# A change to a kernel

A Trainium2 kernel in raw Bass. Each change is traced through the code before it is run; then its result is given, and at the end why.

## The inputs

From the reference program:

~~~python
kernel_name = 'mk_gnn_preln_d4_gnn_r32_772ee2'
~~~

The reference program's inputs, by name, type and shape:

~~~text
x: float32 [3125, 96]
src: int32 [53125]
dst: int32 [53125]
edge_attr_4: float32 [53125, 4]
L0_gnn_W_in: float32 [96, 96]
L0_gnn_b_in: float32 [96]
L0_gnn_gcn_W: float32 [3, 96, 96]
L0_gnn_gcn_b: float32 [3, 96]
L0_gnn_W_out: float32 [96, 96]
L0_gnn_b_out: float32 [96]
L1_gnn_W_node: float32 [96, 96]
L1_gnn_b_node: float32 [96]
L1_gnn_g_node: float32 [96]
L1_gnn_beta_node: float32 [96]
L1_gnn_W_edge: float32 [4, 96]
L1_gnn_b_edge: float32 [96]
L1_gnn_g_edge: float32 [96]
L1_gnn_beta_edge: float32 [96]
L1_gnn_W_msg: float32 [288, 96]
L1_gnn_b_msg: float32 [96]
L1_gnn_g_msg: float32 [96]
L1_gnn_beta_msg: float32 [96]
L2_gnn_W: float32 [96, 96]
L2_gnn_att_src: float32 [96]
L2_gnn_att_dst: float32 [96]
L2_gnn_bias: float32 [96]
L3_gnn_Wl: float32 [96, 96]
L3_gnn_bl: float32 [96]
L3_gnn_Wr: float32 [96, 96]
L3_gnn_gamma: float32 [96]
L3_gnn_beta: float32 [96]
~~~

## The kernel

This version passes the check below. Parts that the changes do not touch are left out, as marked.

~~~python
import concourse.bass as bass
import numpy as np
from concourse import mybir
from contextlib import ExitStack
DT = mybir.dt
ALU = mybir.AluOpType
ACT = mybir.ActivationFunctionType
AX = mybir.AxisListType
N, E, D, DE = 3125, 53125, 96, 4
# ... lines 10 to 27 stand in the diff
LN_EPS = 1e-5
BN_EPS = 1e-5
LOGIT_BOUND = 40.0
# ... lines 31 to 33 left out
def build_program(nc, x, dst_tiles, src_tiles, dst_lanes, dst_runs, src_runs, edge_attr_T, weights_T,
                  weights_msg_edge, edge_W, edge_cols, bias_rows, out):
    fp32, fp16, bf16, i32, i16, u32 = DT.float32, DT.float16, DT.bfloat16, DT.int32, DT.int16, DT.uint32
    ctx = ExitStack()
    with ctx:
        def sb(name, shape, dt):
            return ctx.enter_context(nc.sbuf_tensor(name, shape, dt))
        def sem(name):
            return ctx.enter_context(nc.semaphore(name))
        def carver(region):
            at = [0]
            def take(lanes, words):
                piece = region[0:lanes, at[0]:at[0] + words]
                at[0] += words
                assert at[0] <= region.shape[1], at[0]
                return piece
            return take
        P_dram = nc.dram_tensor("src_part", [N, D], fp32).ap()
        Q_dram = nc.dram_tensor("dst_part", [N, D], fp32).ap()
        F_dram = nc.dram_tensor("dst_part_at_first_edge", [E, D], fp32).ap()
        S_dram = nc.dram_tensor("running_sums", [E, D], fp32).ap()
        F_runs = F_dram.rearrange("(p j) c -> p j c", p=P)
        S_runs = S_dram.rearrange("(p j) c -> p j c", p=P)
        CT = sb("counts_T", [P, B, NPAD], fp16)
        CT_words = CT[:, :, :].rearrange("p b n -> p (b n)").bitcast(fp32)
        NWORDS = B * NPAD // 2
# ... lines 60 to 72 stand in the diff
        upto_pos = sb("edges_upto", [P, 2, B], fp32)
        dinv = sb("dinv", [P, B], fp32)
        lnm = sb("lnm", [P, B], fp32)
        lnv = sb("lnv", [P, B], fp32)
        row_of = sb("row_of", [P, 2, B], i32)
        bn_rows = sb("bn_rows", [P, 2, D], fp32)
# ... lines 79 to 85 stand in the diff
        cols = take(RR, 3 * RC).rearrange("p (r c) -> p r c", r=3)
        e_dst = take(RR, RC * P).bitcast(i32)
        e_src = take(RR, RC * P).bitcast(i32)
        f_q, f_r = take(RR, RC * P), take(RR, RC * P)
        sel = take(RR, RC * S // 2).bitcast(fp16).rearrange("p (c s) -> p c s", c=RC)
        sel_a = take(RR, S // 2).bitcast(fp16)
        tq = take(RR, 4 * RC * P // 2 ).bitcast(fp16).rearrange("p (q c i) -> p q c i", q=4, c=RC)
# ... lines 93 to 104 stand in the diff
        run_ring = take(P, 2 * T).bitcast(i32).rearrange("p (r t) -> p r t", r=2)
# ... lines 106 to 117 stand in the diff
        RE = take(D, 2 * G * P).rearrange("p (s w) -> p s w", s=2)
        squares = take(P, G * P)
        SO, Dr = (take(P, 2 * G * D).rearrange("p (s k c) -> p s k c", s=2, k=G) for _ in range(2))
        same = take(P, T)
# ... lines 122 to 135 left out
        take = carver(AR)
        HS = take(P, B * (D + 1)).rearrange("p (b c) -> p b c", b=B)
# ... lines 138 to 150 left out
        H = AR[0:P, 0:2400].rearrange("p (b c) -> p b c", c=D)
        SPL = AR[0:P, 2400:4800].bitcast(fp16).rearrange("p (s b c) -> p s b c", s=2, c=D)
        take = carver(AR[:, 4800:6000])
        top_spread = take(P, P)
# ... lines 155 to 160 stand in the diff
        PS = ctx.enter_context(nc.psum_tensor("PS", [128, 4096], fp32))
        PT = [PS[:, 1024 * k:1024 * k + 640].rearrange("p (k c) -> p k c", c=128) for k in range(2)]
        PO = [PS[:, 2048 + 1024 * k:2048 + 1024 * k + 640].rearrange("p (k c) -> p k c", c=128) for k in range(2)]
# ... lines 164 to 170 stand in the diff
        att_w = sem("att_w")
        ends_ready, ends_psum = sem("ends_ready"), sem("ends_psum")
        att_added, att_bounded = sem("att_added"), sem("att_bounded")
        max_step, acc_T, diag_ready, row_psum = (
            sem("max_step"), sem("acc_T"), sem("diag_ready"), sem("row_psum"))
        att_cols, bend_done, exp_done, w_done, att_psum = (
# ... lines 177 to 185 stand in the diff
        ld_d = [sem(f"ld_d{k}") for k in range(2)]
        st_s = [sem(f"st_s{k}") for k in range(2)]
        rows_here = [sem(f"rows_here{k}") for k in range(4)]
        pq_ready, p_stored, q_stored, q_first, d_scattered = (
            sem("pq_ready"), sem("p_stored"), sem("q_stored"), sem("q_first"), sem("d_scattered"))
        pre_psum, pre_relu, src_in, z_ready, q_step, s_step, y_done, sq_done, sq_summed, rpart_psum = (
            sem("pre_psum"), sem("pre_relu"), sem("src_in"), sem("z_ready"), sem("q_step"), sem("s_step"), sem("y_done"),
# ... lines 193 to 195 left out
        def reach(eng, s, v):
            if not isinstance(v, int) or v > 0:
                eng.wait_ge(s, v)
# ... lines 199 to 208 left out
        def before(it, c, end=NCH):
            return not isinstance(it, int) or 4 * it + c < end
        def src_blocks(eng, body, last=True):
            for i in range(5):
                body(i, i)
            with eng.Fori(0, (B - 5) // 10 - (not last)) as it:
                for j in range(5, 15):
                    body(it * 10 + j, j % 10)
            if not last:
# ... lines 218 to 232 stand in the diff
        split_ready, agg_psum, agg_sbuf = sem("split_ready"), sem("agg_psum"), sem("agg_sbuf")
        var_ready, std_ready = sem("var_ready"), sem("std_ready")
        y_ready, bn_sum = sem("y_ready"), sem("bn_sum")
        tb_ones = sem("tb_ones")
        out_ready, stored = sem("out_ready"), sem("stored")
        block = ctx.enter_context(nc.Block())
        @block.sync
        def _(sp):
# ... lines 241 to 246 left out
            for k in range(8):
                sp.dma_start(WT[0:D, k, :], weights_T[k]).then_inc(ld_w, 16)
            sp.dma_start(WT[D:D + 1, :, :], bias_rows[0:8].rearrange("(o k) c -> o k c", o=1)).then_inc(ld_w, 16)
            sp.wait_ge(runs_below, 1)
            sp.dma_start(X[:, :, :], x.rearrange("(b p) c -> p b c", p=P)).then_inc(ld_x, 16)
            for k, row in enumerate((11, 12, 13, 4)):
# ... lines 253 to 267 stand in the diff
            sp.dma_start(WT[D:D + 1, 0:3, :], bias_rows[8:11].rearrange("(o k) c -> o k c", o=1)).then_inc(ld_w, 16)
            for k in range(4):
                sp.dma_start(ROWS[:, k, :], bias_rows[14 + k:15 + k, :].to_broadcast([P, D])).then_inc(ld_p, 16)
# ... lines 271 to 275 left out
            def load_idx(it, c):
                slot, used = ring(it, c, 4)
# ... lines 278 to 286 left out
            def load_attr_and_dst(it, c):
                slot, i = c % 2, it * 4 + c
# ... lines 289 to 315 left out
            for k in range(2):
                sp.dma_start(ROWS[:, k, :], bias_rows[21 + k:22 + k, :].to_broadcast([P, D])).then_inc(ld_p, 16)
            for g in range(NG):
                sp.wait_ge(out_ready, g + 1)
                sp.dma_start(out.rearrange("(b p) c -> p b c", p=P)[:, G * g:G * g + G, :], X[:, G * g:G * g + G, :]
                             ).then_inc(stored, 16)
# ... lines 322 to 328 stand in the diff
                      allow_small_or_imprecise_dtypes=True).then_inc(pool_consts, 1)
# ... lines 330 to 344 stand in the diff
                    if n >= 2:
                        pool.wait_ge(runs_counted, n - 1)
                    pool.indirect_dma_start(out=run_ring[:, n % 2, :], out_offset=None, in_=dst_runs,
# ... lines 348 to 354 stand in the diff
                                        ).then_inc(d_scattered, 16)
            pool.wait_ge(q_stored, 16)
            pool.wait_ge(q_step, 1)
            pool.indirect_dma_start(out=QB[:, 0, 0, :], out_offset=None, in_=Q_dram,
                                    in_offset=bass.IndirectOffsetOnAxis(ap=dst_first[:, :].bitcast(u32), axis=0)).then_inc(q_first, 16)
# ... lines 360 to 389 left out
        def _(dve):
            chain = [0]
            def link(ins):
                chain[0] += 1
                ins.then_inc(dve_chain, 1)
                dve.wait_ge(dve_chain, chain[0])
            def floor_div(out, in_, d):
                link(dve.tensor_scalar(out, in_, 1.0 / d, 0.5 / d - 0.5, ALU.mult, ALU.add))
                link(dve.tensor_scalar(out, out, ROUND, ROUND, ALU.add, ALU.subtract))
            r_w0, r_w1, r_d, r_z, r_cum, r_o, r_next, r_v = (rows[:, k, :] for k in range(8))
            dve.wait_ge(ld_rows, 32)
            floor_div(r_w0, rows_i[:, 0, :], W)
            floor_div(r_w1, rows_i[:, 1, :], W)
# ... lines 403 to 409 stand in the diff
            link(dve.tensor_copy(r_next[:, 0:T - 1], r_o[:, 1:T]))
            dve.tensor_tensor(r_v, r_w0, r_o, ALU.subtract).then_inc(step_rows, 1)
            dve.wait_ge(ld_edges, 48)
            floor_div(f_q, e_src, P)
# ... lines 414 to 434 left out
            HALF = S // 2
            dve.wait_ge(step_tables, 1)
            for h in range(2):
                s = slice(h * HALF, (h + 1) * HALF)
                ps = [PS[0:P, (4 * h + q) * 512:(4 * h + q) * 512 + HALF] for q in range(4)]
                link(dve.tensor_copy(keyL[:, s], ps[0]))
# ... lines 441 to 487 stand in the diff
            def over_blocks(v, nb=B):
                return v.unsqueeze(2).to_broadcast([P, nb, D])
            def over_nodes(v, nb=B):
                return v.to_broadcast([P, nb, D])
            def rsqrt(v):
                n_chain[0] += 1
                dve.wait_ge(std_ready, n_chain[0])
                link(dve.reciprocal(v, v))
# ... lines 496 to 539 left out
            def split(scale, scaled_first):
                reach(dve, agg_psum, len(PB) * n_split[0])
                n_split[0] += 1
                for k in range(len(PB)):
# ... lines 544 to 546 left out
                    dve.scalar_tensor_tensor(SPL[:, 1, bl, :], v, scale, SPL[:, 0, bl, :], ALU.mult, ALU.subtract
                                             ).then_inc(split_ready, 1)
            def summed_products(use):
                for k in range(len(PB)):
                    bl, nb = blocks_of(k)
                    dve.wait_ge(prod_psum, n_prod[0] + 1)
# ... lines 553 to 576 stand in the diff
            layer_norm()
            def to_h(bl, ps, g):
# ... lines 579 to 583 left out
            for l in range(3):
# ... lines 585 to 588 left out
                def conv(k, bl, nb, ps):
# ... lines 590 to 593 left out
                    if k == len(PB) - 1 and l == 2:
                        ins.then_inc(h_ready, 1)
                    else:
                        link(ins)
# ... lines 598 to 609 stand in the diff
            n_bn = [0]
            def sum_nodes(v, row):
                dve.tensor_reduce(row, v.rearrange("p b c -> p c b"), AX.X, ALU.add).then_inc(y_ready, 1)
                n_bn[0] += 1
                dve.wait_ge(bn_sum, n_bn[0])
            def batch_norm(v, square, gamma, beta, use, then=None):
                mean, scale = bn_rows[:, 0:1, :], bn_rows[:, 1:2, :]
# ... lines 617 to 861 left out
            batch_norm(H, Y, ROWS[:, 0:1, :], ROWS[:, 1:2, :],
                       use=lambda bl: dve.scalar_tensor_tensor(X[:, bl, :], H[:, bl, :], 0.0, X[:, bl, :], ALU.max, ALU.add
                                                               ).then_inc(out_ready, 1))
# ... lines 865 to 871 stand in the diff
                                     start=True, stop=True)
            last.then_inc(step_cols, 1)
            pe.wait_ge(tile_tables, 1)
            HALF = S // 2
            for h in range(2):
                for q in range(4):
                    for c in range(RC):
                        last = pe.matmul(PS[0:P, (4 * h + q) * 512:(4 * h + q) * 512 + HALF], tq[:, q, c, :],
                                         sel[:, c, h * HALF:(h + 1) * HALF], start=(c == 0), stop=(c == RC - 1))
            last.then_inc(step_tables, 1)
            pe.wait_ge(runs_below, 1)
            pe.wait_ge(step_tables_used, 1)
            for q in range(2):
                for b in range(B):
# ... lines 886 to 913 stand in the diff
                pe.wait_ge(prod_used, n_prod[0]) if n_prod[0] else None
                for g in range(NG):
# ... lines 916 to 920 left out
                    for k in range(G):
                        last = pe.transpose(PT[n_t[0] % 2][0:D, k, 0:P], H[:, g * G + k, :], ident[:, :])
# ... lines 923 to 925 left out
            def products(w, rows_in, more=None):
                for g in range(NG):
                    if n_prod[0] >= 2:
                        pe.wait_ge(prod_used, n_prod[0] - 1)
                    for k in range(G):
                        n0 = (g * G + k) * P
                        last = pe.matmul(PO[n_prod[0] % 2][0:P, k, 0:D], TB[0:rows_in, n0:n0 + P], WT[0:rows_in, w, :],
                                         start=True, stop=True)
                        if more is not None:
# ... lines 935 to 941 stand in the diff
                    n0, nn = PB[k]
                    for s in range(2):
                        last = pe.matmul(PS[0:D, 512 * (k % 4):512 * (k % 4) + nn],
                                         SPL[:, s, b, :] if isinstance(b, int) else SPL[:, s, bass.ds(b, 1), :].rearrange("p o c -> p (o c)"),
                                         CT[:, b, n0:n0 + nn] if isinstance(b, int) else CT[:, bass.ds(b, 1), n0:n0 + nn].rearrange("p o n -> p (o n)"),
                                         start=first and s == 0, stop=final and s == 1)
                    return last
                def product(k):
                    n0, nn = PB[k]
                    pe.wait_ge(agg_sbuf, done + k + 1)
                    reach(pe, prod_used, n_prod[0] - 1)
                    for c in range(nn // P):
                        last = pe.matmul(PO[n_prod[0] % 2][0:P, c, 0:D], TB[0:D, n0 + c * P:n0 + (c + 1) * P], WT[0:D, w, :],
                                         start=True, stop=True)
                    last.then_inc(prod_psum, 1)
# ... lines 957 to 981 stand in the diff
            for l in range(3):
                pe.wait_ge(top_ready, l + 1)
# ... lines 984 to 992 stand in the diff
            products(6, D)
            products(5, D + 1)
# ... lines 995 to 1002 left out
            def pre(it, c):
# ... lines 1004 to 1006 left out
                for k in range(G):
                    last = pe.matmul(psE[:, k, :], eW[:, :], ea[:, slot, k * P:(k + 1) * P], start=True, stop=True)
                last.then_inc(pre_psum, 1)
            def edge_step(it, c):
# ... lines 1011 to 1013 left out
                for k in range(G):
                    last = pe.matmul(psR[c % 2][:, k, :], RE[:, c % 2, k * P:(k + 1) * P], W3[:, :], start=True, stop=True)
# ... lines 1016 to 1024 left out
            for g in range(NG):
# ... lines 1026 to 1028 left out
                for k in range(G):
                    last = pe.matmul(PO[n_prod[0] % 2][0:P, k, 0:D], tail_hot[g * G + k], SO[:, 0, G - 1, :], start=True, stop=True)
# ... lines 1031 to 1054 left out
            for k, (n0, nn) in enumerate(DST):
                nc_ = nn // P
                reach(pe, ox_ready, k - 1)
                def weighted(i, slot):
# ... lines 1059 to 1064 left out
                    for c in range(nc_):
                        last = pe.matmul(PSO[k % 2][:, c, 0:D + 1], att[:, slot % 5, c * P:(c + 1) * P],
# ... lines 1067 to 1071 left out
                for c in range(nc_):
                    last = pe.matmul(PSO[k % 2][:, c, 0:D + 1], att[:, (B - 1) % 5, c * P:(c + 1) * P], HS[:, B - 1, :],
# ... lines 1074 to 1080 left out
        def _(act):
            n_t, n_prod, n_agg, n_var = [0], [0], [0], [0]
            def root(v):
                n_var[0] += 1
                act.wait_ge(var_ready, n_var[0])
                act.activation(v, v, ACT.Sqrt).then_inc(std_ready, 1)
            def transposes():
                if n_prod[0]:
                    act.wait_ge(prod_psum, n_prod[0])
                for g in range(NG):
                    act.wait_ge(hT_psum, n_t[0] + 1)
                    act.activation(TB[0:D, g * G * P:(g + 1) * G * P].rearrange("p (k n) -> p k n", k=G),
                                   PT[n_t[0] % 2][0:D, :, 0:P], ACT.Copy).then_inc(hT_sbuf, 1)
# ... lines 1094 to 1164 stand in the diff
            root(lnv[:, :])
            transposes()
# ... lines 1167 to 1230 left out
    zeros = np.zeros(D, np.float32)
# ... lines 1232 to 1234 left out
    rows = [i["L0_gnn_b_in"], zeros, zeros, zeros, i["L0_gnn_b_out"], i["L1_gnn_b_node"], zeros, i["L1_gnn_b_msg"],
            zeros, i["L3_gnn_bl"], zeros, *i[gcn + "b"],
            *(i["L1_gnn_" + k] for k in ("g_node", "beta_node", "g_msg", "beta_msg")),
            *(i["L2_gnn_" + k] for k in ("att_src", "att_dst", "bias")), i["L3_gnn_gamma"], i["L3_gnn_beta"]]
# ... lines 1239 to 1255 left out
~~~

## The check

Each version is built for the chip and then run in the instruction-level simulator with its race detector on. The run must end, and the outputs must be finite and agree with the reference within bounds. A version can fail by a data race, a semaphore race, a deadlock, NaN or inf, wrong values, a read of memory that it has not written, or a refusal by the build. The simulator fills memory that was never written with NaN and refuses most reads of bytes that still belong to an earlier tile.

## Change 1, to the kernel above

~~~diff
--- before.py
+++ after.py
@@ -10,18 +10,22 @@
 P = 125
 B = N // P
 T = E // P
-W = 10
+W = 20
 NWIN = -(-N // W)
-NPAD = NWIN * W
+NPAD = N + 1
 U = 8
 S = -(-(T + NWIN - 1) // U) * U
-RING = 4
-AHEAD = 3
-SPAD = S + AHEAD
+SLOTS = 6
+HOTS = 6
+PER_WAIT = 4
 RC, RR = 5, T // 5
 ROUND = 12582912.0
 G = 5
 NG = B // G
+ST = 500
+NST = -(-E // ST)
+UNITS = 3 * 7 * B
+STAT_AT = {i * UNITS // NST: i for i in range(NST)}
 PB = [(b * 500, min(500, N - b * 500)) for b in range(7)]
 DST = PB[-1:] + PB[:-1]
 NCH = T // G
@@ -60,13 +64,11 @@
         CT_own = [CT[:, :, :].rearrange("p b n -> p (b n)")[:, 0:(B - 1) * (NPAD + P)].rearrange("p (b w) -> p b w", b=B - 1)[:, :, 0:P],
                   CT[:, B - 1:B, (B - 1) * P:B * P]]
         SETUP = 12600
-        POOL_ZEROS, DVE_ZEROS = 5600, 4400
         X = sb("X", [P, B, D], fp32)
         AR = sb("arena", [128, 9125], fp32)
         ident = sb("ident", [P, P], fp32)
         identb = sb("identb", [P, P], bf16)
         ones = sb("ones", [P, P], fp32)
-        iota_w = sb("iota_w", [P, B * W], i16)
         WT = sb("weights", [D + 1, 8, D], fp32)
         ROWS = sb("node_row_params", [P, 4, D], fp32)
         node_id = sb("node_id", [P, B], fp32)
@@ -79,7 +81,7 @@
         W3 = sb("W3", [D, D], fp32)
         eW = sb("eW", [DE + 1, D], fp32)
         ecols = sb("ecols", [D, 6], fp32)
-        tcol = iota_w[0:D, :].bitcast(fp32)[:, 0:D + 1]
+        esum = sb("esum", [D, 2, NST], fp32)
         take = carver(CT_words[:, NWORDS - SETUP:NWORDS])
         rows = take(1, 8 * T).rearrange("p (r t) -> p r t", r=8)
         rows_i = take(1, 2 * T).bitcast(i32).rearrange("p (r t) -> p r t", r=2)
@@ -93,12 +95,13 @@
         wrow = take(P, S)
         trow = take(P, S)
         take = carver(AR)
-        keyL = take(P, SPAD)
-        keyR = take(P, SPAD)
+        keyL = take(P, S)
+        keyR = take(P, S)
         onehotL = take(P, U * 64).bitcast(bf16).rearrange("p (r k) -> p r k", r=U)[:, :, 0:P]
-        dist = take(P, U * 64).bitcast(bf16).rearrange("p (r k) -> p r k", r=U)[:, :, 0:P]
-        onehotR = take(P, 4 * B * W // 2).bitcast(fp16).rearrange("p (r k) -> p r k", r=4)
-        win_addr = take(1, S).bitcast(i32)
+        onehotR = take(P, U * B * W // 2).bitcast(fp16).rearrange("p (r k) -> p r k", r=U)
+        slot_at = take(1, S).bitcast(i32)
+        slot_wait = take(1, S // PER_WAIT).bitcast(i32)
+        steps_upto = take(1, 2 * P).bitcast(i32)
         iota_s = take(P, S // 2).bitcast(i16)
         below_words = take(P, 3126)
         below = below_words.bitcast(bf16).rearrange("p (q n) -> p q n", q=2)
@@ -106,12 +109,11 @@
         node_edge, counted = take(P, 2 * B), take(P, 2 * B)
         run_last = take(P, 1).bitcast(i32)
         ones_b = take(P, 1).bitcast(bf16)[:, 0:1]
-        zeros = take(P, G * D)
-        esum = take(D, 2 * NCH).rearrange("p (q i) -> p q i", q=2)
-        take = carver(below_words)
-        attr = take(DE + 1, G * P)
-        feat = take(D, G * P)
-        feat_sq = take(D, G * P)
+        zeros = below_words[:, 0:G * D]
+        wlast, wdiv = below_words[0:1, 0:S], below_words[0:1, S:2 * S]
+        wsign = [below_words[0:P, 2 * S:3 * S], below_words[0:P, 4 * S:5 * S]]
+        iota_w = below_words[:, 3 * S:3 * S + B * W // 2].bitcast(i16)
+        upto_col = counted[:, 2 * B - 2:2 * B]
         iota_n = X[:, :, :].rearrange("p b c -> p (b c)").bitcast(i16)[:, 0:3126]
         take = carver(AR)
         ea = take(DE + 1, 2 * G * P).rearrange("p (s w) -> p s w", s=2)
@@ -155,6 +157,9 @@
         maxima = take(P, len(PB))
         top, half_scale, unscale = take(P, 1), take(P, 1), take(P, 1)
         dinv_unscaled = take(P, B)
+        spare = take(P, 2 * ST)
+        attr = spare[0:DE + 1, :].rearrange("p (s w) -> p s w", s=2)
+        tcol = spare[0:D, 0:D + 1]
         Y = AR[0:P, 2400:4800].rearrange("p (b c) -> p b c", c=D)
         TB = AR[0:D + 1, 6000:9125]
         TMP = [AR[0:P, 6000 + n0:6000 + n0 + nn // P * D].rearrange("p (b c) -> p b c", c=D) for n0, nn in PB]
@@ -164,7 +169,8 @@
         psR = [PS[0:P, 1024 * k:1024 * k + 640].rearrange("p (k c) -> p k c", c=128)[:, :, 0:D] for k in (1, 2)]
         psE = PT[0][0:D, :, 0:P]
         msg_sq = PS[0:P, 3072:3072 + G * D]
-        psF = PS[0:D, 2048:2688].rearrange("p (k c) -> p k c", c=128)[:, :, 0:P]
+        psF = [PS[0:D, 512 * k:512 * k + ST] for k in (5, 7)]
+        slots = [PS[0:P, 512 * k:512 * k + B * W] for k in range(SLOTS)]
         PSA = PS[0:P, 1024:1536].rearrange("p (c n) -> p c n", c=4)
         att_rows = [[PS[0:P, 512 * (3 + 2 * k + r):512 * (3 + 2 * k + r) + 512] for r in range(2)] for k in range(2)]
         PSO = [PS[0:P, 512 * k:512 * k + 512].rearrange("p (c n) -> p c n", c=4) for k in range(2)]
@@ -177,9 +183,11 @@
             sem("att_cols"), sem("bend_done"), sem("exp_done"), sem("w_done"), sem("att_psum"))
         turns = sem("turns")
         ox_ready, tanh_done = sem("ox_ready"), sem("tanh_done")
-        d_zero, zeros_set = sem("d_zero"), sem("zeros_set")
-        attr_ones, ld_attr, sq_read, sq_total = sem("attr_ones"), sem("ld_attr"), sem("sq_read"), sem("sq_total")
-        ea_ones, stat_pre, feat_free, stat_sums = sem("ea_ones"), sem("stat_pre"), sem("feat_free"), sem("stat_sums")
+        d_zero = [sem(f"d_zero{k}") for k in range(5)]
+        zeros_set = sem("zeros_set")
+        attr_ones, sq_read, sq_total = sem("attr_ones"), sem("sq_read"), sem("sq_total")
+        ld_attr = [sem(f"ld_attr{k}") for k in range(2)]
+        ea_ones, stat_pre, feat_here, stat_sums = sem("ea_ones"), sem("stat_pre"), sem("feat_here"), sem("stat_sums")
         edge_shift, edge_const, edge_const_psum, ld_e = sem("edge_shift"), sem("edge_const"), sem("edge_const_psum"), sem("ld_e")
         ld_ea = [sem(f"ld_ea{k}") for k in range(2)]
         ld_idx = [sem(f"ld_idx{k}") for k in range(4)]
@@ -218,15 +226,15 @@
                 for i in range(B - 10, B - 1):
                     body(i, i % 10)
         ld_edges, ld_rows, ld_w, ld_x, ld_p = sem("ld_edges"), sem("ld_rows"), sem("ld_w"), sem("ld_x"), sem("ld_p")
-        pool_consts, counts_zero = sem("pool_consts"), sem("counts_zero")
+        pool_consts = sem("pool_consts")
         dve_chain = sem("dve_chain")
         step_rows, step_cols, tile_tables, step_tables, step_tables_used = (
             sem("step_rows"), sem("step_cols"), sem("tile_tables"), sem("step_tables"), sem("step_tables_used"))
         runs_below, runs_below_sum, run_rows_known, runs_counted = (
             sem("runs_below"), sem("runs_below_sum"), sem("run_rows_known"), sem("runs_counted"))
         run_rows_here = [sem(f"run_rows_here{k}") for k in range(2)]
-        left_dist, left_hot = sem("left_dist"), sem("left_hot")
-        onehots, step_counts, counts_added = sem("onehots"), sem("step_counts"), sem("counts_added")
+        upto_cols, win_tables, win_iota, hots_zero = sem("upto_cols"), sem("win_tables"), sem("win_iota"), sem("hots_zero")
+        onehots, step_counts, window_out, slot_free = sem("onehots"), sem("step_counts"), sem("window_out"), sem("slot_free")
         h_ready, hT_psum, hT_sbuf = sem("h_ready"), sem("hT_psum"), sem("hT_sbuf")
         prod_psum, prod_used = sem("prod_psum"), sem("prod_used")
         top_ready = sem("top_ready")
@@ -253,15 +261,15 @@
                 sp.dma_start(ROWS[:, k, :], bias_rows[row:row + 1, :].to_broadcast([P, D])).then_inc(ld_p, 16)
             for dram, tile in ((edge_W, eW[:, :]), (edge_cols, ecols[:, 0:2]), (weights_msg_edge, W3[:, :])):
                 sp.dma_start(tile, dram).then_inc(ld_e, 16)
+            sp.wait_ge(zeros_set, 1)
+            for i in range(NCH):
+                reach(sp, d_zero[i % 5], 16 * (i // 5))
+                sp.dma_start(F_runs[:, i * G:i * G + G, :], zeros.rearrange("p (k c) -> p k c", k=G)).then_inc(d_zero[i % 5], 16)
             sp.wait_ge(attr_ones, 1)
-            sp.wait_ge(zeros_set, 1)
-            def load_attr(i):
-                sp.dma_start(attr[0:DE, :], edge_attr_T[:, bass.ds(i * (G * P), G * P)]).then_inc(ld_attr, 16)
-                sp.dma_start(F_runs[:, bass.ds(i * G, G), :], zeros.rearrange("p (k c) -> p k c", k=G)).then_inc(d_zero, 16)
-            load_attr(0)
-            with sp.Fori(1, NCH) as i:
-                sp.wait_ge(stat_pre, i)
-                load_attr(i)
+            for i in range(NST):
+                n = min(ST, E - i * ST)
+                reach(sp, stat_pre, i - 1)
+                sp.dma_start(attr[0:DE, i % 2, 0:n], edge_attr_T[:, i * ST:i * ST + n]).then_inc(ld_attr[i % 2], 16)
             sp.wait_ge(layer_done, 1)
             for k in range(3):
                 sp.dma_start(WT[0:D, k, :], weights_T[8 + k]).then_inc(ld_w, 16)
@@ -322,7 +330,6 @@
             sp.wait_ge(stored, 16 * NG)
         @block.gpsimd
         def _(pool):
-            pool.iota(iota_w[:, :], pattern=[[1, B * W]], base=0, channel_multiplier=0).then_inc(pool_consts, 1)
             pool.iota(iota_s, pattern=[[1, S]], base=0, channel_multiplier=0).then_inc(pool_consts, 1)
             pool.iota(iota_n, pattern=[[1, 3126]], base=0, channel_multiplier=0).then_inc(pool_consts, 1)
             pool.iota(node_id[:, :], pattern=[[P, B]], base=0, channel_multiplier=1,
@@ -330,15 +337,18 @@
             pool.memset(ident[:, :], 0.0).then_inc(pool_consts, 1)
             pool.memset(ones[:, :], 1.0).then_inc(pool_consts, 1)
             pool.memset(ones_b, 1.0).then_inc(pool_consts, 1)
-            pool.wait_ge(pool_consts, 7)
+            pool.wait_ge(pool_consts, 6)
             pool.affine_select(out=ident[:, :], in_=ident[:, :], compare_op=ALU.not_equal, fill=1.0,
                                base=0, pattern=[[-1, P]], channel_multiplier=1).then_inc(pool_consts, 1)
-            pool.wait_ge(pool_consts, 8)
+            pool.wait_ge(pool_consts, 7)
             pool.tensor_copy(identb[:, :], ident[:, :]).then_inc(pool_consts, 1)
-            pool.memset(CT_words[:, 0:NWORDS - SETUP], 0.0).then_inc(counts_zero, 1)
+            pool.memset(onehotL[:, 0, :], 0.0).then_inc(hots_zero, 1)
+            pool.memset(onehotR[:, 0, :], 0.0).then_inc(hots_zero, 1)
+            pool.wait_ge(runs_below_sum, 1)
+            pool.iota(iota_w, pattern=[[1, B * W]], base=0, channel_multiplier=0).then_inc(win_iota, 1)
+            pool.wait_ge(run_rows_known, 1)
+            pool.wait_ge(win_tables, 2)
             pool.memset(zeros, 0.0).then_inc(zeros_set, 1)
-            pool.wait_ge(run_rows_known, 1)
-            pool.memset(CT_words[:, NWORDS - SETUP:NWORDS - SETUP + POOL_ZEROS], 0.0).then_inc(counts_zero, 1)
             for q in range(2):
                 for b in range(B):
                     n = q * B + b
@@ -348,7 +358,8 @@
                                             in_offset=bass.IndirectOffsetOnAxis(ap=row_of[:, q, b:b + 1].bitcast(u32), axis=0)
                                             ).then_inc(run_rows_here[n % 2], 16)
             pool.wait_ge(pq_ready, 1)
-            pool.wait_ge(d_zero, 16 * NCH)
+            for k in range(5):
+                pool.wait_ge(d_zero[k], 16 * (NCH // 5))
             for b in range(B):
                 pool.indirect_dma_start(out=F_dram, out_offset=bass.IndirectOffsetOnAxis(ap=row_of[:, 0, b:b + 1].bitcast(u32), axis=0),
                                         in_=H[:, b, :], in_offset=None, bounds_check=E - 1, oob_is_err=False
@@ -403,7 +414,7 @@
             link(dve.tensor_tensor(r_d, r_w1, r_w0, ALU.subtract))
             link(dve.memset(r_z, 0.0))
             link(dve.tensor_tensor_scan(r_cum, r_d, r_z, 0.0, ALU.add, ALU.add))
-            dve.wait_ge(pool_consts, 9)
+            dve.wait_ge(pool_consts, 8)
             link(dve.tensor_tensor(r_o, r_cum, r_d, ALU.subtract))
             link(dve.tensor_tensor(r_o, r_o, iota_s[0:1, 0:T], ALU.add))
             link(dve.memset(r_next, 30000.0))
@@ -441,47 +452,36 @@
                 link(dve.tensor_tensor(wrow[:, s], ps[3], iota_s[:, s], ALU.add))
                 link(dve.tensor_tensor(trow[:, s], ps[1], wrow[:, s], ALU.subtract))
                 link(dve.scalar_tensor_tensor(keyR[:, s], trow[:, s], float(B * W), ps[2], ALU.mult, ALU.add))
-            link(dve.memset(keyL[:, S:SPAD], -1.0))
-            link(dve.memset(keyR[:, S:SPAD], -1.0))
-            dve.tensor_scalar(win_addr, wrow[0:1, :], float(NWIN - 1), None, ALU.min).then_inc(step_tables_used, 1)
-            dve.wait_ge(step_tables_used, 1)
+            dve.engine_nop().then_inc(step_tables_used, 1)
             dve.wait_ge(runs_below_sum, 1)
             link(dve.tensor_scalar(upto_pos[:, :, :], PS[0:P, 0:2 * B].rearrange("p (q b) -> p q b", q=2), float(P - 1), None, ALU.min))
             link(dve.tensor_scalar(node_edge[:, 0:B], node_id[:, :], 0.5, None, ALU.add))
             link(dve.tensor_scalar(node_edge[:, B:2 * B], node_id[:, :], 0.5, None, ALU.subtract))
             dve.tensor_copy(row_of[:, :, :], upto_pos[:, :, :]).then_inc(run_rows_known, 1)
-            dve.memset(CT_words[:, NWORDS - DVE_ZEROS:NWORDS], 0.0).then_inc(counts_zero, 1)
-            dve.memset(attr, 1.0).then_inc(attr_ones, 1)
-            dve.engine_nop().then_inc(feat_free, 1)
-            dve.wait_ge(counts_zero, 4)
-            def onehot(slot, n):
-                dve.tensor_scalar(onehotR[:, slot, :], iota_w[:, :], keyR[:, bass.ds(n, 1)], None, ALU.is_equal).then_inc(onehots, 1)
-            for n in range(AHEAD):
-                onehot(n, n)
-            dve.engine_nop().then_inc(counts_added, RING)
-            def count_adds(first, steps):
-                _, win = nc.values_load_multi_w_load_instructions(
-                    win_addr[0:1, bass.ds(first, steps)], engines=[mybir.EngineType.DVE], min_val=0, max_val=NWIN - 1,
-                    skip_runtime_bounds_check_because="a sorted list's windows, clamped to the last")
-                for j in range(steps):
-                    if (j + AHEAD) % U == U - 1:
-                        dve.tensor_scalar(onehotL[:, U - 1, :], iota_w[:, 0:P], keyL[:, bass.ds(first + (j + AHEAD), 1)], None, ALU.is_equal)
-                    onehot((j + AHEAD) % 4, first + (j + AHEAD))
-                    dve.wait_ge(step_counts, first + (j + 1))
-                    dve.wait_ge(counts_added, first + (j + RING))
-                    window = CT[:, :, bass.ds(win[j] * W, W)]
-                    dve.tensor_tensor(window, window, PS[0:P, 512 * (j % RING):512 * (j % RING) + B * W].rearrange("p (b w) -> p b w", b=B),
-                                      ALU.add).then_inc(counts_added, 1)
-            with dve.Fori(0, S // (2 * U)) as it:
-                count_adds(it * (2 * U), 2 * U)
-            if S % (2 * U):
-                count_adds(S - U, U)
+            dve.wait_ge(run_rows_known, 1)
+            link(dve.tensor_scalar(wlast, wrow[0:1, :], float(NWIN - 1), None, ALU.min))
+            floor_div(wdiv, wlast, SLOTS)
+            link(dve.scalar_tensor_tensor(wdiv, wdiv, -float(SLOTS), wlast, ALU.mult, ALU.add))
+            link(dve.tensor_scalar(slot_at, wdiv, 512.0, None, ALU.mult))
+            link(dve.tensor_scalar(slot_wait, wlast.rearrange("p (g j) -> p g j", j=PER_WAIT)[:, :, PER_WAIT - 1], 1.0, None, ALU.add))
+            dve.engine_nop().then_inc(win_tables, 1)
+            dve.wait_ge(step_counts, 1 + U)
+            dve.tensor_scalar(steps_upto, PS[0:1, 7 * 512:7 * 512 + 2 * P], 0.5, 0.5 * S + (1.0 + U), ALU.mult, ALU.add).then_inc(win_tables, 1)
+            dve.wait_ge(win_iota, 1)
+            dve.wait_ge(slot_free, SLOTS)
+            with dve.Fori(0, S // U) as it:
+                for j in range(U):
+                    s = it * U + j
+                    dve.wait_ge(step_counts, it * U + (j + 2))
+                    dve.tensor_scalar(onehotL[:, j, :], iota_w[:, 0:P], keyL[:, bass.ds(s, 1)], None, ALU.is_equal)
+                    dve.tensor_scalar(onehotR[:, j, :], iota_w[:, :], keyR[:, bass.ds(s, 1)], None, ALU.is_equal).then_inc(onehots, 1)
             dve.wait_ge(runs_counted, 2 * B)
             link(dve.tensor_scalar(counted, counted, 0.5, 0.5 * T, ALU.mult, ALU.add))
             link(dve.scalar_tensor_tensor(upto_pos[:, :, :], upto_pos[:, :, :], float(T),
                                           counted.rearrange("p (q b) -> p q b", q=2), ALU.mult, ALU.add))
             link(dve.tensor_tensor(deg[:, :], upto_pos[:, 0, :], upto_pos[:, 1, :], ALU.subtract))
-            dve.wait_ge(counts_added, S + RING)
+            dve.wait_ge(window_out, NWIN)
+            dve.memset(attr, 1.0).then_inc(attr_ones, 1)
             for own in CT_own:
                 link(dve.tensor_tensor(own, own, identb[:, :].unsqueeze(1).to_broadcast([P, own.shape[1], P]), ALU.add))
             n_prod, n_chain = [0], [0]
@@ -553,24 +553,6 @@
                     use(k, bl, nb, PO[n_prod[0] % 2][0:P, 0:nb, 0:D])
                     n_prod[0] += 1
                 dve.wait_ge(prod_used, n_prod[0])
-            s_ = lambda k: ecols[:, k:k + 1]
-            dve.wait_ge(stat_sums, NCH)
-            dve.wait_ge(ld_e, 48)
-            link(dve.tensor_reduce(ecols[:, 3:5], esum, AX.X, ALU.add))
-            link(dve.tensor_scalar(ecols[:, 3:5], ecols[:, 3:5], 1.0 / E, None, ALU.mult))
-            link(dve.tensor_tensor(s_(5), s_(3), s_(2), ALU.add))
-            link(dve.tensor_tensor(s_(5), s_(5), s_(5), ALU.mult))
-            link(dve.tensor_tensor(s_(4), s_(4), s_(5), ALU.subtract))
-            dve.tensor_scalar(s_(4), s_(4), 0.0, BN_EPS, ALU.max, ALU.add).then_inc(var_ready, 1)
-            rsqrt(s_(4))
-            link(dve.tensor_tensor(s_(4), s_(4), s_(0), ALU.mult))
-            link(dve.tensor_tensor(s_(5), s_(3), s_(4), ALU.mult))
-            link(dve.memset(tcol, 0.0))
-            dve.tensor_tensor(tcol[:, D:D + 1], s_(1), s_(5), ALU.subtract).then_inc(edge_const, 1)
-            dve.wait_ge(edge_const_psum, 1)
-            dve.wait_ge(ld_w, 144)
-            link(dve.tensor_scalar(W3[:, :], W3[:, :], s_(4), None, ALU.mult))
-            link(dve.tensor_tensor(WT[D:D + 1, 7, :], WT[D:D + 1, 7, :], PS[D:D + 1, 0:D], ALU.add))
             dve.tensor_scalar(dinv[:, :], deg[:, :], 1.0, None, ALU.add).then_inc(var_ready, 1)
             rsqrt(dinv[:, :])
             dve.wait_ge(ld_x, 16)
@@ -598,12 +580,30 @@
                     if l < 2:
                         scaled(k)
                 summed_products(conv)
+            s_ = lambda k: ecols[:, k:k + 1]
+            dve.wait_ge(stat_sums, NST)
+            dve.wait_ge(ld_e, 48)
+            link(dve.tensor_reduce(ecols[:, 3:5], esum[:, :, :], AX.X, ALU.add))
+            link(dve.tensor_scalar(ecols[:, 3:5], ecols[:, 3:5], 1.0 / E, None, ALU.mult))
+            link(dve.tensor_tensor(s_(5), s_(3), s_(2), ALU.add))
+            link(dve.tensor_tensor(s_(5), s_(5), s_(5), ALU.mult))
+            link(dve.tensor_tensor(s_(4), s_(4), s_(5), ALU.subtract))
+            dve.tensor_scalar(s_(4), s_(4), 0.0, BN_EPS, ALU.max, ALU.add).then_inc(var_ready, 1)
+            rsqrt(s_(4))
+            link(dve.tensor_tensor(s_(4), s_(4), s_(0), ALU.mult))
+            link(dve.tensor_tensor(s_(5), s_(3), s_(4), ALU.mult))
+            link(dve.memset(tcol, 0.0))
+            dve.tensor_tensor(tcol[:, D:D + 1], s_(1), s_(5), ALU.subtract).then_inc(edge_const, 1)
             def to_x(bl, ps, g):
                 dve.tensor_tensor(X[:, bl, :], ps, X[:, bl, :], ALU.add).then_inc(prod_used, 1)
                 dve.wait_ge(prod_used, n_prod[0] + 1)
                 deviations(bl, G)
             products(to_x)
             dve.engine_nop().then_inc(layer_done, 1)
+            dve.wait_ge(edge_const_psum, 1)
+            dve.wait_ge(ld_w, 144)
+            link(dve.tensor_scalar(W3[:, :], W3[:, :], s_(4), None, ALU.mult))
+            link(dve.tensor_tensor(WT[D:D + 1, 7, :], WT[D:D + 1, 7, :], PS[D:D + 1, 0:D], ALU.add))
             layer_norm(known=True)
             def relu_to_y(bl, ps, g):
                 dve.tensor_scalar(Y[:, bl, :], ps, 0.0, None, ALU.max).then_inc(prod_used, 1)
@@ -865,7 +865,7 @@
         @block.tensor
         def _(pe):
             pe.wait_ge(step_rows, 1)
-            pe.wait_ge(pool_consts, 9)
+            pe.wait_ge(pool_consts, 8)
             for k, r in enumerate((5, 6, 7)):
                 for c in range(RC):
                     last = pe.matmul(PS[0:RR, k * RC + c:k * RC + c + 1], rows[:, r, c * RR:(c + 1) * RR], ones[0:1, 0:1],
@@ -886,28 +886,30 @@
                     last = pe.matmul(PS[0:P, q * B + b:q * B + b + 1], below[:, q, b * P:(b + 1) * P], ones_b, start=True, stop=True)
             last.then_inc(runs_below_sum, 1)
             pe.wait_ge(run_rows_known, 1)
-            def count_step(it, j):
-                pe.wait_ge(onehots, it * U + (j + 1))
-                if j % 4 == 0:
-                    pe.wait_ge(left_hot, it * 2 + (j // 4 + 1))
-                pe.wait_ge(counts_added, it * U + (j + 1))
-                pe.matmul(PS[0:P, 512 * (j % RING):512 * (j % RING) + B * W], onehotL[:, j, :], onehotR[:, j % 4, :],
-                          start=True, stop=True).then_inc(step_counts, 1)
-            stats = NCH
-            pe.wait_ge(ld_e, 48)
-            with pe.Fori(0, stats) as it:
+            pe.wait_ge(upto_cols, 2)
+            for q in range(2):
+                last = pe.matmul(PS[0:1, 7 * 512 + q * P:7 * 512 + (q + 1) * P], upto_col[:, q:q + 1], ident[:, :], start=True, stop=True)
+            last.then_inc(step_counts, 1 + U)
+            pe.wait_ge(hots_zero, 2)
+            for k in range(SLOTS):
+                last = pe.matmul(slots[k], onehotL[:, 0, :], onehotR[:, 0, :], start=True, stop=True)
+            last.then_inc(slot_free, SLOTS)
+            pe.wait_ge(win_tables, 2)
+            freed = pe.alloc_register("windows_freed")
+            with pe.Fori(0, S // U) as it:
+                _, at = nc.values_load_multi_w_load_instructions(
+                    slot_at[0:1, bass.ds(it * U, U)], engines=[mybir.EngineType.PE], min_val=0, max_val=512 * (SLOTS - 1),
+                    skip_runtime_bounds_check_because="a remainder by the number of slots, times a bank")
+                _, free = nc.values_load_multi_w_load_instructions(
+                    slot_wait[0:1, bass.ds(it * (U // PER_WAIT), U // PER_WAIT)], engines=[mybir.EngineType.PE], min_val=1, max_val=NWIN,
+                    skip_runtime_bounds_check_because="a window that is clamped to the last, plus one")
                 for j in range(U):
-                    count_step(it, j)
-                    if j == 0:
-                        pe.wait_ge(ld_attr, it * 16 + 16)
-                        pe.wait_ge(feat_free, it + 1)
-                    if j < G:
-                        last = pe.matmul(psF[:, j, :], eW[:, :], attr[:, j * P:(j + 1) * P], start=True, stop=True)
-                    if j == G - 1:
-                        last.then_inc(stat_pre, 1)
-            with pe.Fori(stats, S // U) as it:
-                for j in range(U):
-                    count_step(it, j)
+                    if j % PER_WAIT == 0:
+                        pe.reg_alu(freed, free[j // PER_WAIT], 1, ALU.max)
+                        pe.wait_ge(slot_free, freed)
+                    pe.wait_ge(onehots, it * U + (j + 1))
+                    pe.matmul(PS[0:P, bass.ds(at[j], B * W)], onehotL[:, j, :], onehotR[:, j, :], start=False, stop=True,
+                              skip_group_check=True).then_inc(step_counts, 1)
             n_t, n_prod, n_agg = [0], [0], [0]
             n_h = [0]
             def transposes(grouped=False):
@@ -935,7 +937,12 @@
                             last = pe.matmul(PO[n_prod[0] % 2][0:P, k, D:D + 2], TB[0:D, n0:n0 + P], more, start=True, stop=True)
                     last.then_inc(prod_psum, 1)
                     n_prod[0] += 1
-            def edge_sums(w):
+            def feature_matmul(i):
+                n = min(ST, E - i * ST)
+                pe.wait_ge(ld_attr[i % 2], (i // 2 + 1) * 16)
+                reach(pe, stat_sums, i - 1)
+                pe.matmul(psF[i % 2][:, 0:n], eW[:, :], attr[:, i % 2, 0:n], start=True, stop=True).then_inc(stat_pre, 1)
+            def edge_sums(w, layer=None):
                 done = len(PB) * n_agg[0]
                 n_agg[0] += 1
                 def src_block(k, b, first=False, final=False):
@@ -957,25 +964,20 @@
                     n_prod[0] += 1
                 for k in range(len(PB)):
                     reach(pe, agg_sbuf, done + k - 3)
-                    if k == 0:
-                        for b in range(B - 1):
-                            if b % 4 == 0:
-                                pe.wait_ge(split_ready, done + b // 4 + 1)
-                            src_block(k, b, first=b == 0)
-                        pe.wait_ge(split_ready, done + len(PB))
-                    else:
-                        for b in range(4):
-                            src_block(k, b, first=b == 0)
-                        product(k - 1)
-                        with pe.Fori(0, 4) as it:
-                            for j in range(5):
-                                src_block(k, it * 5 + (j + 4))
-                    src_block(k, B - 1, final=True).then_inc(agg_psum, 1)
+                    for b in range(B):
+                        if k == 0 and b % 4 == 0:
+                            pe.wait_ge(split_ready, done + b // 4 + 1)
+                        last = src_block(k, b, first=b == 0, final=b == B - 1)
+                        if b == B - 1:
+                            last.then_inc(agg_psum, 1)
+                        if k and b == 3:
+                            product(k - 1)
+                        if layer is not None and (layer * len(PB) + k) * B + b in STAT_AT:
+                            feature_matmul(STAT_AT[(layer * len(PB) + k) * B + b])
                 product(len(PB) - 1)
             pe.wait_ge(ld_w, 144)
-            pe.wait_ge(counts_added, RING + S)
-            pe.wait_ge(edge_const, 1)
-            pe.matmul(PS[0:D + 1, 0:D], tcol, W3[:, :], start=True, stop=True).then_inc(edge_const_psum, 1)
+            pe.wait_ge(window_out, NWIN)
+            pe.wait_ge(ld_e, 48)
             pe.wait_ge(tb_ones, 1)
             transposes(grouped=True)
             products(0, D + 1)
@@ -984,9 +986,12 @@
                 reach(pe, prod_used, n_prod[0] - 1)
                 pe.matmul(PO[n_prod[0] % 2][0:P, 0, 0:P], top_spread, ident[:, :], start=True, stop=True).then_inc(prod_psum, 1)
                 n_prod[0] += 1
-                edge_sums(1 + l)
+                edge_sums(1 + l, l)
             transposes()
+            pe.wait_ge(stat_sums, NST)
             products(4, D)
+            pe.wait_ge(edge_const, 1)
+            pe.matmul(PS[0:D + 1, 0:D], tcol, W3[:, :], start=True, stop=True).then_inc(edge_const_psum, 1)
             transposes(grouped=True)
             pe.wait_ge(tb_ones, 2)
             products(7, D + 1)
@@ -1094,71 +1099,65 @@
                     n_t[0] += 1
             def ones_row():
                 act.activation(TB[D:D + 1, :], ones[D:D + 1, 0:1].to_broadcast([1, N]), ACT.Copy).then_inc(tb_ones, 1)
-            def agg_out():
+            def feature_sums(i):
+                n = min(ST, E - i * ST)
+                v = psF[i % 2][:, 0:n]
+                act.wait_ge(stat_pre, i + 1)
+                act.activation(v, v, ACT.Relu, accum_out=esum[:, 0, i:i + 1]).then_inc(feat_here, 1)
+                act.wait_ge(feat_here, i + 1)
+                if i == 0:
+                    act.activation(ecols[:, 2:3], esum[:, 0, 0:1], ACT.Copy, scale=-1.0 / ST).then_inc(edge_shift, 1)
+                    act.wait_ge(edge_shift, 1)
+                act.activation(v, v, ACT.Square, bias=ecols[:, 2:3], accum_out=esum[:, 1, i:i + 1]).then_inc(stat_sums, 1)
+            def agg_out(layer=None):
                 for k, (n0, nn) in enumerate(PB):
+                    if layer is not None:
+                        first = (layer * len(PB) + k) * B
+                        for u in range(first, first + B):
+                            if u in STAT_AT:
+                                feature_sums(STAT_AT[u])
                     act.wait_ge(agg_psum, n_agg[0] + 1)
                     act.activation(TB[0:D, n0:n0 + nn], PS[0:D, 512 * (k % 4):512 * (k % 4) + nn], ACT.Copy).then_inc(agg_sbuf, 1)
                     n_agg[0] += 1
-            def left_onehots(it, h):
-                reach(act, left_hot, it * 2 + (h - 1))
-                js = range(4 * h, 4 * h + 4 - h)
-                for j in js:
-                    act.activation(dist[:, j, :], iota_w[:, 0:P], ACT.Abs, bias=keyL[:, bass.ds(it * U + j, 1)],
-                                   scale=-1.0).then_inc(left_dist, 1)
-                act.wait_ge(left_dist, it * (U - 1) + js[-1] + 1)
-                reach(act, step_counts, it * U + 4 * (h - 1))
-                act.activation(onehotL[:, js[0]:js[-1] + 1, :], dist[:, js[0]:js[-1] + 1, :], ACT.Relu,
-                               bias=ones[:, 0:1], scale=-1.0).then_inc(left_hot, 1)
-            def count_row(it, r):
-                act.wait_ge(run_rows_here[r], it * 16 + 16)
-                act.activation(run_ring[:, r, :], run_ring[:, r, :], ACT.Sign, bias=node_edge[:, bass.ds(it * 2 + r, 1)],
-                               scale=-1.0, accum_out=counted[:, bass.ds(it * 2 + r, 1)]).then_inc(runs_counted, 1)
+            def count_row(n):
+                act.wait_ge(run_rows_here[n % 2], n // 2 * 16 + 16)
+                act.activation(run_ring[:, n % 2, :], run_ring[:, n % 2, :], ACT.Sign, bias=node_edge[:, n:n + 1],
+                               scale=-1.0, accum_out=counted[:, n:n + 1]).then_inc(runs_counted, 1)
+            def clear(k):
+                act.activation(slots[k], ones[0:P, 0:1].to_broadcast([P, B * W]), ACT.Copy, scale=0.0).then_inc(slot_free, 1)
             act.wait_ge(run_rows_known, 1)
-            act.activation(CT_words[:, NWORDS - SETUP + POOL_ZEROS:NWORDS - DVE_ZEROS],
-                           ones[0:P, 0:1].to_broadcast([P, SETUP - POOL_ZEROS - DVE_ZEROS]), ACT.Copy, scale=0.0).then_inc(counts_zero, 1)
-            act.wait_ge(runs_below_sum, 1)
-            def feature_sum(i):
-                act.wait_ge(stat_pre, i + 1)
-                reach(act, stat_sums, i)
-                act.activation(feat.rearrange("p (k n) -> p k n", k=G), psF, ACT.Relu,
-                               accum_out=esum[:, 0, bass.ds(i, 1)]).then_inc(feat_free, 1)
-            def feature_squares(i):
-                act.wait_ge(feat_free, i + 2)
-                if isinstance(i, int):
-                    act.activation(ecols[:, 2:3], esum[:, 0, 0:1], ACT.Copy, scale=-1.0 / (G * P)).then_inc(edge_shift, 1)
-                    act.wait_ge(edge_shift, 1)
-                act.activation(feat_sq, feat, ACT.Square, bias=ecols[:, 2:3],
-                               accum_out=esum[:, 1, bass.ds(i, 1)]).then_inc(stat_sums, 1)
-            def round_of(it, rows, stats=True):
-                left_onehots(it + 1, 0)
-                if rows:
-                    count_row(it, 0)
-                if stats:
-                    feature_sum(it)
-                left_onehots(it + 1, 1)
-                if rows:
-                    count_row(it, 1)
-                if stats:
-                    feature_squares(it)
-            left_onehots(0, 0)
-            left_onehots(0, 1)
-            round_of(0, True)
-            with act.Fori(1, B) as it:
-                round_of(it, True)
-            with act.Fori(B, NCH) as it:
-                round_of(it, False)
-            with act.Fori(NCH, S // U - 1) as it:
-                round_of(it, False, False)
-            root(ecols[:, 4:5])
-            act.wait_ge(d_zero, 16 * NCH)
+            for q in range(2):
+                act.activation(wsign[q], wrow, ACT.Sign, bias=node_edge[:, q:q + 1], scale=-1.0, accum_out=upto_col[:, q:q + 1]
+                               ).then_inc(upto_cols, 1)
+            act.wait_ge(win_tables, 2)
+            steps = act.alloc_register("steps_upto")
+            for w in range(NWIN):
+                if w % U == 0:
+                    n = min(U, NWIN - w)
+                    _, upto = nc.values_load_multi_w_load_instructions(
+                        steps_upto[0:1, w:w + n], engines=[mybir.EngineType.Activation], min_val=1 + U, max_val=S + 1 + U,
+                        skip_runtime_bounds_check_because="a count of steps, plus what the count starts from")
+                n = min(W, N - w * W)
+                act.reg_alu(steps, upto[w % U], 1, ALU.max)
+                act.wait_ge(step_counts, steps)
+                act.activation(CT[:, :, w * W:w * W + n], slots[w % SLOTS].rearrange("p (b w) -> p b w", b=B)[:, :, 0:n], ACT.Copy
+                               ).then_inc(window_out, 1)
+                if w:
+                    act.wait_ge(window_out, w)
+                    clear((w - 1) % SLOTS)
+                if w % 3 == 2 and w // 3 < 2 * B:
+                    count_row(w // 3)
+            for k in range(5):
+                act.wait_ge(d_zero[k], 16 * (NCH // 5))
             root(dinv[:, :])
             root(lnv[:, :])
             ones_row()
             transposes()
             n_prod[0] += NG
             for l in range(3):
-                agg_out()
+                agg_out(l)
                 n_prod[0] += len(PB) + 1
+            root(ecols[:, 4:5])
             transposes()
             ones_row()
             n_prod[0] += NG
~~~

### Trace

1. Hunks in order, alteration only.
- Constants: `W` 20, `NPAD` 3126, `SLOTS` 6, `ST` 500; hence `NWIN`=157, `S`=584, `NST`=107.
- The `iota_w` tensor and the old `esum` view of the arena go; a new `esum` [96,2,107] arrives.
- Arena: U-deep `onehotR`, `slot_at`, `slot_wait`, `steps_upto`; `zeros`, `wlast`, `wdiv`, `wsign`, `iota_w` become views of `below_words`.
- `spare` carries `attr` and `tcol`; `psF` takes banks 5 and 7; `slots` takes banks 0 to 5.
- Semaphores: five `d_zero`, two `ld_attr`, and `win_tables`, `upto_cols`, `slot_free`, `window_out`.
- SP: zero DMAs first, then attr loads. Pool: no CT zeroing, later `iota_w` and `zeros`.
- DVE: only one-hots in the loop, `memset(attr)` after the windows, edge statistics later.
- PE: PSUM accumulation per window at register offsets; `feature_matmul` inside `edge_sums`. ACT: window copies, clears, feature sums.

2. Space. CT has 25·3126·2 = 156300 B, AR 36500 and X 9600, making 202400. ident, identb and ones add 1250, WT 3072, ROWS 1536, the printed small tensors about 1570, W3, eW and ecols 792, and esum 856. That gives about 211600 B with an allowance for unprinted [P,B] tensors, against about 212,800. It is close, but the net change is only -200 -500 +856 = +156 B. No refusal shows.

3. Carvers. AR: 584+584+512+2000+584+146+250+292 = 4952; `below_words` to 8078; `run_ring` 8928; then 50+50+1+1 = 9030, under 9125. The SETUP carve only shrinks with S. In `below_words`, `wlast`/`wdiv` take 0:1168, `wsign` 1168:1752 and 2336:2920, `iota_w` 1752:2002. These are mutually disjoint. `zeros` 0:480 overlaps `wlast`, and `pool.wait_ge(win_tables, 2)` precedes its memset.

4. Does every CT column get written without the zeroing? ACT writes w·20 to w·20+20 for w=0..155 and 3120:3125 for w=156. Column 3125 stays unwritten. `PB` stops at 3125, and the first `CT_own` view uses 24·3251 = 78024 elements with block b at 3251b+0..124, which is inside columns b·125 to b·125+124. These reads are covered.

5. Is `wrow`, inside CT's tail, overwritten too early? ACT reads it into `wsign`, and DVE reads it for `wlast`. The first CT copy sits behind `act.wait_ge(win_tables, 2)`. Its second increment needs `step_counts` 9, hence `upto_cols` 2. Both reads are finished.

6. PSUM bits. Six `start=True` matmuls of zero one-hots set the bits in banks 0 to 5. ACT clears leave bits alone, as the Trainium skill's PSUM page says for ScalarE writes, so `start=False` adds onto zero. Slot reuse: step window w waits for `slot_free` w+1. That value counts 6 plus the clears through window w-6. Clear of w-6 is issued at ACT trip w-5. Groups of four steps span fewer windows than six where windows are contiguous, so no cycle appears.

7. One-hot reuse. For s=0 DVE waits `step_counts` 2, met by the initial 9. For s=8 it waits 10, which is step 0 finished. For s=583 it waits 585, which is step 575 finished. Correct.

8. When does ACT read the last window? The wait uses the unclamped `wrow`: count c(w) of `wrow` ≤ w, plus 9. Real steps number at most 425+156 = 581, yet the PE runs 584. `wrow` is `ps[3] + iota_s`; if the selected last tile extends to the end (`r_next` is 30000 there), tail steps have windows 157, 158, 159. They are clamped by `wlast` to 156, whose slot is 156%6 = 0. ACT waits for 581+9 = 590 and copies bank 0. PE steps 581 to 583 also write bank 0, gated by `slot_free` 157 and `onehots`, neither depending on that copy. The selection lines 414 to 434 are left out, but the printed formula and clamp point this way. The added values are zeros, yet the access is an unordered PE write and ACT read in one bank.

9. Where does `attr` lie? The carve starts at AR column 4800: `top_spread` 125, `maxima` 7, three single columns, `dinv_unscaled` 25, total 160. `spare` is AR 4960:5960 and `attr` is lanes 0:5 of it. `zeros` is AR 4952:5432 in 125 lanes. They share columns 4960:5432 in lanes 0 to 4.

10. Is `dve.memset(attr, 1.0)` ordered after the zero DMAs? SP reads `zeros` in 85 DMAs incrementing `d_zero[0..4]`. DVE waits `runs_counted` 50 and `window_out` 157, then memsets. ACT waits for `d_zero` only after its last window copy. Pool waits for `d_zero` only after its run-row gathers. `runs_counted` depends on those gathers, which precede Pool's wait. SP's own `reach` stops five DMAs back. So no chain leads from the last zero DMAs to the memset. A late DMA could scatter 1.0 into F. Timing may favour the DMAs, but nothing orders them.

11. Does SP close it by issue order? Its attr loads follow `attr_ones`, the memset's own increment, so they come after it. They too write `attr` while earlier zero DMAs may still read, and the DMA page of the Trainium skill gives no order between two DMAs without a completion wait.

12. Feature banks. `psF` sits on banks 5 and 7, and PO's k=4 piece lies there. `product(k)` uses c ≤ 3, banks 4 and 6 only; `products(4, D)` waits `stat_sums` NST. `i*525//107` gives distinct units. `stat_pre`, i-1 and `stat_sums`, i-1 protect the two slots. This part holds.

13. Weighing. The memset of `attr` over `zeros` in step 10 is unordered on every schedule and rests wholly on printed offsets and waits; the tail steps in step 8 are a second unordered pair. Neither stops the run or must change values, so the race detector should be the first to object. The forecast is a data race.

Verdict before the run: it fails with a data race (chance of passing: 12 in 100).

### Result

The version failed with a data race.

~~~text
PsumBankConflict: PSUM bank conflict (core 0): Activation READ(PS) and the earlier PE WRITE(PS) both use PSUM bank 0, partitions 0-31, and nothing orders them: the earlier instruction is PE instruction #695 and engine Activation is only synchronized with PE instructions through #693.
Prior Instruction I-6665 :  PE Matmult out=[dt.float32@PS_set:R[PE_tmp_6663][[4096, 125], [1, 500]]] in=[dt.float16@arena_set+5860:[[18250, 125], [1, 500]], dt.bfloat16@arena_set+2976:[[18250, 125], [1, 125]]] start_tensor_calc=False stop_tensor_calc=True tile_size=(128, 128) tile_position=(0, 0)  update:S[step_counts]++1
Current Instruction I-11436 : ACT Activation wait:S[step_counts]>=R[Activation_steps_upto] out=[dt.float16@counts_T_set+3120:[[78150, 125], [3126, 25], [1, 5]]] in=[dt.float32@PS_set:[[4096, 125], [20, 25], [1, 5]], 0, 1, 0] func=ActivationFunctionType.Copy  update:S[window_out]++1
~~~

## Trying a fix

Step 8 found this: `onehotR` begins at fp16 element 3360, so 5860 is slot 5, which fits step 581, first of the tail; `R[Activation_steps_upto]` leaves #695 uncovered. The last window must await all S steps. Step 10's missing `d_zero` order before `dve.memset(attr, 1.0)` is mended too.

~~~diff
--- before.py
+++ after.py
@@ -482,4 +482,6 @@
             link(dve.tensor_tensor(deg[:, :], upto_pos[:, 0, :], upto_pos[:, 1, :], ALU.subtract))
             dve.wait_ge(window_out, NWIN)
+            for k in range(5):
+                dve.wait_ge(d_zero[k], 16 * (NCH // 5))
             dve.memset(attr, 1.0).then_inc(attr_ones, 1)
             for own in CT_own:
@@ -1140,5 +1142,5 @@
                 n = min(W, N - w * W)
                 act.reg_alu(steps, upto[w % U], 1, ALU.max)
-                act.wait_ge(step_counts, steps)
+                act.wait_ge(step_counts, steps if w < NWIN - 1 else S + 1 + U)
                 act.activation(CT[:, :, w * W:w * W + n], slots[w % SLOTS].rearrange("p (b w) -> p b w", b=B)[:, :, 0:n], ACT.Copy
                                ).then_inc(window_out, 1)
~~~

The count reaches 9 + 584 = 593, and the last steps need only `slot_free` 157, met by the clear of window 150, so the longer wait cannot lock. Each `d_zero` ends at 16 * 17 = 272 without needing `attr_ones`. The memset and later attr loads then follow every read of `zeros`. The remaining risk is a hidden fault in the moved edge statistics or the feature banks, which the run has not reached. Chance of passing: 76 in 100.

The patched version passed the check.

The run confirms that the longer last wait closes the reported pair; it does not test the `d_zero` waits alone, and the patched version was not run on a chip. In the cause, "first of the tail" is false: #693 is step 579, so step 580 is likely the first. In the forecast, "need only" is false: they also wait for `onehots`. The patch cures the fault.

## Why change 1 failed

The rule is the message's PSUM bank check. The Trainium skill's PSUM page gives the chip's side: a TensorE write and a ScalarE read in one bank and quadrant at once raise `PSUM_COLLISION`, and the reader mostly gets wrong data. A chip could be harmed whenever the two overlap (not run). Before the change, DVE waited in `count_adds` for each step's matmul, clamped or not, before it read the bank.

The trace in hindsight. The forecast was right. Step 8 decided it, but step 13 put another pair first.
- Step 8, "ACT waits for 581+9 = 590": the printed PE code issues 15 + 40 + 50 + 2 + 6 = 113 matmuls before the loop, so the message gives 580 + 9 = 589. 581 is only the upper bound, reached when no tile boundary falls on a window boundary.
- Step 8, "PE steps 581 to 583" and "windows 157, 158, 159": step 580 belongs too, and the windows run likely to 160.
- Step 11, "gives no order", is too broad: within one queue of one DMA engine a later write comes after an earlier read. Nothing orders the two across engines, over which a DMA's packets may be spread, so the missing wait remains a fault.
- Step 13 ranks the `attr` memset first, but `dve.wait_ge(window_out, NWIN)` puts it after the racing copy.

Step 8 rested on the left-out selection lines; the result bears it out on the tail. The second fault, in steps 10 and 11, was not reported. The patched version lacks it: it waits for all five `d_zero` before the memset.

To carry over. When one engine reads a PSUM bank that matmuls write, every matmul issued to that bank in a quadrant that is read must be ordered before the read or after it, even one that adds zero. Padding steps clamped onto a slot are such matmuls, and a wait that counts unclamped entries misses them.
